# A change to a kernel

A Trainium2 kernel in Tile for eight cores. Each change is traced through the code before it is run; then its result is given, and at the end why.

## The inputs

From the reference program:

~~~python
kernel_name = 'mk_decoder_preln_d1_seqx_r4_3567b8'
~~~

The reference program's inputs, by name, type and shape, before any split over the cores:

~~~text
x: bfloat16 [64, 256, 256]
ctx_1024: bfloat16 [64, 120, 256]
L0_attn_W: bfloat16 [768, 256]
L0_attn_b: bfloat16 [768]
L0_xattn_Wq: bfloat16 [256, 256]
L0_xattn_Wkv: bfloat16 [32, 256]
L0_xattn_Wc: bfloat16 [256, 256]
L0_ffn_W_router: bfloat16 [256, 4]
L0_ffn_W1: bfloat16 [4, 256, 1024]
L0_ffn_b1: bfloat16 [4, 1024]
L0_ffn_Wo: bfloat16 [1024, 256]
L0_ffn_bo: bfloat16 [256]
L0_ffn_ln_gamma: bfloat16 [256]
L0_ffn_ln_beta: bfloat16 [256]
~~~

## The kernel

This version passes the check below. Parts that the changes do not touch are left out, as marked.

~~~python
from concourse import bass, mybir
from concourse.masks import make_identity
from concourse.kernels.custom_comms.mesh import tile_mesh_allgather_device
BF = mybir.dt.bfloat16
F32 = mybir.dt.float32
ALU = mybir.AluOpType
ACTF = mybir.ActivationFunctionType
AX = mybir.AxisListType
GROUPS = [list(range(8))]
NB = 8
M = 120
SCALE = 0.25
NEG = -1.0e30
EARLY = 2
LIMIT_SELF = 3600.0 / 540
LIMIT_CROSS = 3600.0 * 16 / 270
def input_shard_spec():
    return {}
class Consts:
    pass
def load_consts(tc, nc, ins, cp, wp):
    c = Consts()
    c.ident = cp.tile([128, 128], BF, name="ident")
    make_identity(nc, c.ident[:])
    c.w_raw = wp.tile([128, 6, 256], BF, name="w_raw")
    nc.scalar.dma_start(out=c.w_raw[:], in_=ins["L0_attn_W"][:, :].rearrange("(i p) c -> p i c", p=128))
    brow = wp.tile([1, 512], BF, name="brow")
# ... lines 28 to 30 left out
    c.wq_raw = wp.tile([128, 2, 256], BF, name="wq_raw")
    nc.scalar.dma_start(out=c.wq_raw[:], in_=ins["L0_xattn_Wq"][:, :].rearrange("(i p) c -> p i c", p=128))
    c.wkv_raw = wp.tile([32, 256], BF, name="wkv_raw")
    nc.scalar.dma_start(out=c.wkv_raw[:], in_=ins["L0_xattn_Wkv"][:, :])
    c.wc_raw = wp.tile([128, 2, 256], BF, name="wc_raw")
    nc.scalar.dma_start(out=c.wc_raw[:], in_=ins["L0_xattn_Wc"][:, :].rearrange("(i p) c -> p i c", p=128))
    c.wr = cp.tile([128, 2, 4], BF, name="wr")
    c.rows = wp.tile([1, 2, 256], BF, name="rows")
    c.bo = cp.tile([128, 256], BF, name="bo")
    nc.gpsimd.memset(c.bo[:], 0.0)
    c.w1 = cp.tile([128, 4, 2, 1024], BF, name="w1")
    c.wo = cp.tile([128, 8, 256], BF, name="wo")
    c.b1 = cp.tile([128, 1024], BF, name="b1")
    nc.gpsimd.memset(c.b1[:], 0.0)
    c.ohT = [cp.tile([128, 256], BF, name=f"ohT{i}") for i in range(NB)]
    for i in range(NB):
        nc.gpsimd.memset(c.ohT[i][:], 0.0)
    c.sel = cp.tile([128, 4, 128], BF, name="sel")
    c.ones = cp.tile([128, 256], BF, name="ones")
    nc.vector.memset(c.ones[:], 1.0)
    c.kz = [cp.tile([128, 2, 8, 256], BF, name=f"kz{i}") for i in range(3)]
    nc.vector.memset(c.kz[0][:], 0.0)
    c.prio = cp.tile([128, 2, 4], F32, name="prio")
    for e in range(4):
        nc.gpsimd.memset(c.prio[:, :, e:e + 1], float(4 - e))
    c.mhalf = cp.tile([128, 2], F32, name="mhalf")
    nc.gpsimd.memset(c.mhalf[:], -0.5)
    c.eps = cp.tile([128, 2], F32, name="eps")
    nc.gpsimd.memset(c.eps[:, 0:1], 1e-5)
    nc.gpsimd.memset(c.eps[:, 1:2], 0.0)
    c.wkeo = cp.tile([128, 2, 2, 4, 32], BF, name="wkeo")
    nc.gpsimd.memset(c.wkeo[:], 0.0)
    return c
def load_late(nc, ins, c):
    nc.sync.dma_start(out=c.wr[:], in_=ins["L0_ffn_W_router"][:, :].rearrange("(k p) e -> p k e", p=128))
    nc.sync.dma_start(out=c.rows[:, 0, :], in_=ins["L0_ffn_ln_gamma"][:].unsqueeze(0))
    nc.sync.dma_start(out=c.rows[:, 1, :], in_=ins["L0_ffn_ln_beta"][:].unsqueeze(0))
    nc.sync.dma_start(out=c.bo[0:1, :], in_=ins["L0_ffn_bo"][:].unsqueeze(0))
    nc.sync.dma_start(out=c.b1[0:4, :], in_=ins["L0_ffn_b1"][:, :])
def load_w1(nc, ins, c, e):
    nc.sync.dma_start(out=c.w1[:, e, :, :], in_=ins["L0_ffn_W1"][e, :, :].rearrange("(k p) i -> p k i", p=128))
    if e == 3:
        nc.sync.dma_start(out=c.wo[:], in_=ins["L0_ffn_Wo"][:, :].rearrange("(i p) o -> p i o", p=128))
def transposed_weight(nc, ps, c, dst, src, lo, hi, act=False):
    for i in range(lo, hi):
        pt = ps.tile([128, 2, 128], BF, tag="mm", name="wt_ps")
        for k in range(2):
            nc.tensor.transpose(pt[:, k, :], src[:, i, k * 128:(k + 1) * 128], c.ident[:])
        if act and i % 2:
            nc.scalar.copy(out=dst[:, :, i * 128:(i + 1) * 128], in_=pt[:])
        else:
            nc.vector.tensor_copy(out=dst[:, :, i * 128:(i + 1) * 128], in_=pt[:])
def prep_biases(nc, cp, ps, c):
    c.wT = cp.tile([128, 2, 768], BF, name="wT")
    c.bqv = cp.tile([128, 2], F32, name="bqv")
    pt = ps.tile([128, 2, 1], F32, tag="mm", name="bq_ps")
    for i in range(2):
        nc.tensor.matmul(pt[:, i, :], lhsT=c.brow[:, i * 128:(i + 1) * 128], rhs=c.ones[0:1, 0:1], start=True, stop=True)
    nc.vector.tensor_copy(out=c.bqv[:], in_=pt[:, :, 0])
    c.bvb = cp.tile([128, 2, 256], F32, name="bvb")
    pb = ps.tile([128, 2, 256], F32, tag="mm", name="bv_ps")
    for j in range(2):
        nc.tensor.matmul(pb[:, j, :], lhsT=c.ones[0:1, 0:128], rhs=c.brow[:, 256:512], start=True, stop=True)
    nc.vector.tensor_copy(out=c.bvb[:], in_=pb[:])
def prep_xattn_weights(nc, cp, ps, c):
    c.wqT = cp.tile([128, 2, 256], BF, name="wqT")
    transposed_weight(nc, ps, c, c.wqT, c.wq_raw, 0, 2)
    c.wcT = cp.tile([128, 2, 256], BF, name="wcT")
    transposed_weight(nc, ps, c, c.wcT, c.wc_raw, 0, 2)
    c.wkvT = cp.tile([128, 2, 32], BF, name="wkvT")
    pt = ps.tile([128, 2, 32], BF, tag="mm", name="wkvt_ps")
# ... lines 102 to 108 left out
def prep_late(nc, cp, ps, c):
    for e in range(4):
        nc.gpsimd.tensor_copy(out=c.sel[:, e, :], in_=c.ident[:, e:e + 1].to_broadcast([128, 128]))
    c.gb = cp.tile([128, 2, 256], F32, name="gb")
    gps = ps.tile([128, 2, 256], F32, tag="mm", name="gb_ps")
    nc.tensor.matmul(gps[:], lhsT=c.ones[0:1, 0:128], rhs=c.rows[:], start=True, stop=True)
    nc.vector.tensor_copy(out=c.gb[:], in_=gps[:])
def ln_stats(nc, wk, x, tag):
    st = wk.tile([128, 2, 6], F32, tag=tag + "st", name="ln_st")
    mv = wk.tile([128, 2, 2], F32, tag=tag + "mv", name="ln_mv")
    for j in range(2):
        nc.vector.bn_stats(out=st[:, j, :], in_=x[:, j, :])
        nc.vector.bn_aggr(out=mv[:, j, :], in_=st[:, j, :])
    return mv
def rstd_act(nc, wk, c, mv, tag, ret=False):
    r = wk.tile([128, 2], F32, tag=tag + "rs", name="rs")
    nc.scalar.activation(out=r[:], in_=mv[:, :, 1], func=ACTF.Ln, bias=c.eps[:, 0:1])
    last = nc.scalar.activation(out=r[:], in_=r[:], func=ACTF.Exp, scale=-0.5)
    return (r, last) if ret else r
def rstd_pool(nc, wk, c, mv, eps, tag):
    r = wk.tile([128, 2], F32, tag=tag + "rs", name="rs")
    nc.vector.tensor_scalar(out=r[:], in0=mv[:, :, 1], scalar1=eps, scalar2=None, op0=ALU.add)
    nc.gpsimd.tensor_tensor(out=r[:], in0=r[:], in1=c.mhalf[:], op=ALU.pow)
    return r
def ln_apply(eng, x, mv, r, out):
    for j in range(2):
        eng.tensor_scalar(out=out[:, j, :], in0=x[:, j, :], scalar1=mv[:, j, 0:1], scalar2=r[:, j:j + 1],
                          op0=ALU.subtract, op1=ALU.mult)
def transpose_tokens(nc, wk, ps, c, src, tag, bufs=None):
    pt = ps.tile([128, 2, 256], BF, tag="mm", name="tt_ps")
    for j in range(2):
        for k in range(2):
            nc.tensor.transpose(pt[:, k, j * 128:(j + 1) * 128], src[:, j, k * 128:(k + 1) * 128], c.ident[:])
    dst = wk.tile([128, 2, 256], BF, tag=tag, name=tag, bufs=bufs)
    nc.vector.tensor_copy(out=dst[:], in_=pt[:])
    return dst
def normalize_half(nc, wk, pv, out):
    r = wk.tile([128, 2, 8, 1], F32, tag="nh_r", name="nh_r")
    nc.vector.reciprocal(out=r[:], in_=pv[:, :, :, 16:17])
    nc.vector.tensor_tensor(out=out.rearrange("p j (h d) -> p j h d", h=8), in0=pv[:, :, :, 0:16],
                            in1=r[:].to_broadcast([128, 2, 8, 16]), op=ALU.mult)
class Phase1:
    def __init__(self, nc, wk, pst, ps, c, xin, cin, x1, x2, st):
        self.nc, self.wk, self.pst, self.ps, self.c = nc, wk, pst, ps, c
        self.xin, self.cin, self.x1, self.x2, self.st = xin, cin, x1, x2, st
        self.d = [{} for _ in range(NB)]
        self.steps = []
    def at(self, slot, prio, fn, *a):
        self.steps.append((slot, prio, len(self.steps), fn, a))
    def plan(self):
        for b in range(NB):
            t = 12 * b
            if b > 0:
                offs = (1, 2, 3, 4, 5, 6, 8) if b == 1 else (t - 20, t - 19, t - 15, t - 13, t - 12, t - 10, t - 9)
                fns = (self.p_stats, self.p_rstd, self.p_apply, self.p_trans, self.p_q, self.p_k, self.p_v)
                for o, fn in zip(offs, fns):
                    self.at(o, 5, fn, b)
            for m in range(2):
                for i in range(4):
                    s0 = t + 6 * m + i
                    self.at(s0 - 1, 0, self.a_s, b, m, i)
                    self.at(s0, 1, self.a_exp, b, m, i)
                    self.at(s0 + 2, 2, self.a_pv, b, m, i)
                self.at(t + 6 * m + 6, 3, self.a_norm, b, m)
            u = t + 12
            self.at(t + 7, 6, self.ctx_kvt, b)
            self.at(t + 10, 6, self.ctx_mk, b)
            self.at(u + 1, 4, self.b_stats, b)
            self.at(u + 2, 4, self.b_rstd, b)
            self.at(u + 3, 4, self.b_apply, b)
            self.at(u + 4, 4, self.b_trans, b)
            self.at(u + 5, 4, self.b_q, b)
            self.at(u + 6, 4, self.b_pick, b)
            self.at(u + 9, 3, self.b_count, b)
            for m in range(2):
                for i in range(2):
                    s0 = u + 10 + 6 * m + i
                    self.at(s0 - 1, 0, self.l_s, b, m, i)
                    self.at(s0, 1, self.l_exp, b, m, i)
                    self.at(s0 + 1, 2, self.l_pv, b, m, i)
                self.at(u + 10 + 6 * m + 3, 3, self.l_norm, b, m)
            w = u + 20
            self.at(w, 4, self.o_trans, b)
            self.at(w + 1, 4, self.o_proj, b)
            self.at(w + 2, 4, self.r_stats, b)
            self.at(w + 3, 4, self.r_rstd, b)
            self.at(w + 4, 4, self.r_apply, b)
            self.at(w + 5, 4, self.r_trans, b)
            self.at(w + 7, 7, self.r_logits, b)
            self.at(w + 9, 7, self.r_onehot, b)
    def run(self):
        for _, _, _, fn, a in sorted(self.steps, key=lambda e: e[:3]):
            fn(*a)
    def p_stats(self, b):
        self.d[b]["mv"] = ln_stats(self.nc, self.wk, self.xin[b], "a")
    def p_rstd(self, b):
        self.d[b]["r"] = rstd_act(self.nc, self.wk, self.c, self.d[b]["mv"], "a")
    def p_apply(self, b):
        d = self.d[b]
        d["xn"] = self.wk.tile([128, 2, 256], BF, tag="xna", name="xna", bufs=2)
        ln_apply(self.nc.vector, self.xin[b], d["mv"], d["r"], d["xn"])
    def p_trans(self, b):
        d = self.d[b]
        d["xnT"] = transpose_tokens(self.nc, self.wk, self.ps, self.c, d["xn"], "xnTa", 2)
    def p_q(self, b):
        self.p_qk(b, 0)
    def p_k(self, b):
        self.p_qk(b, 1)
    def p_qk(self, b, which):
        nc, c, d = self.nc, self.c, self.d[b]
        xnT = d["xnT"]
        pq = self.ps.tile([128, 2, 256], F32, tag="mm", name="pq")
        for m in range(2):
            for k in range(2):
# ... lines 223 to 225 left out
        if which == 0:
            d["q"] = self.wk.tile([128, 2, 256], BF, tag="qT", name="qT")
            nc.vector.tensor_tensor(out=d["q"][:], in0=pq[:], in1=c.bqv[:].unsqueeze(2).to_broadcast([128, 2, 256]),
                                    op=ALU.add)
        else:
            kz = d["kz"] = c.kz[b % 3]
            kT = self.wk.tile([128, 2, 256], BF, tag="kT", name="kT", bufs=2)
            nc.vector.tensor_copy(out=kT[:], in_=pq[:])
            for h in range(8):
                eng = nc.scalar if b == 0 and h % 2 else nc.sync
                eng.dma_start(out=kz[16 * h:16 * h + 16, :, h, :], in_=kT[16 * h:16 * h + 16, :, :])
    def p_v(self, b):
        nc, c, d = self.nc, self.c, self.d[b]
        xnT = d["xnT"]
        v = d["v"] = self.wk.tile([128, 2, 16, 17], BF, tag="v", name="v")
        nc.gpsimd.memset(v[:, :, :, 16:17], 1.0)
        pvv = self.ps.tile([128, 2, 256], F32, tag="mm", name="pvv")
        for s in range(2):
            for k in range(2):
                nc.tensor.matmul(pvv[:, s, :], lhsT=xnT[:, k, s * 128:(s + 1) * 128], rhs=c.wT[:, k, 512:768],
                                 start=(k == 0), stop=(k == 1))
        nc.vector.tensor_tensor(out=v[:, :, :, 0:16], in0=pvv[:].rearrange("p s (h d) -> p s h d", h=16),
                                in1=c.bvb[:].rearrange("p s (h d) -> p s h d", h=16), op=ALU.add)
    def a_s(self, b, m, i):
        nc, d = self.nc, self.d[b]
        kz, q = d["kz"], d["q"]
        sp = d["sp", m, i] = self.ps.tile([128, 2, 512], F32, tag="S", name="sp")
        for e in range(2):
            h = i * 2 + e
            nc.tensor.matmul(sp[:, e, 128:384], lhsT=kz[:, m, h, 0:128], rhs=q[:, m, 0:256], start=True, stop=True)
            nc.tensor.matmul(sp[:, e, 0:128], lhsT=kz[:, m, h, 128:256], rhs=q[:, m, 128:256], start=True, stop=True)
    def a_exp(self, b, m, i):
        nc, d = self.nc, self.d[b]
        sp = d.pop(("sp", m, i))
        pT = d["pT", m, i] = self.wk.tile([128, 2, 3, 128], BF, tag="pT", name="pT", bufs=5)
        nc.scalar.activation(out=pT[:].rearrange("p h b t -> p h (b t)"), in_=sp[:, :, 0:384], func=ACTF.Exp,
                             scale=SCALE)
        nc.gpsimd.affine_select(out=pT[:, :, 0:2, :], in_=pT[:, :, 0:2, :], pattern=[[0, 2], [0, 2], [1, 128]],
                                compare_op=ALU.is_ge, fill=0.0, base=0, channel_multiplier=-1)
    def a_pv(self, b, m, i):
        nc, d = self.nc, self.d[b]
        if i == 0:
            d["pva"] = self.ps.tile([128, 2, 8, 17], F32, tag="pv", name="pva")
        pv, v = d["pva"], d["v"]
        pT = d.pop(("pT", m, i))
        for gi in range(2):
            hl = i * 2 + gi
            h = m * 8 + hl
            nc.tensor.matmul(pv[:, 0, hl, :], lhsT=pT[:, gi, 1, :], rhs=v[:, 0, h, :], start=True, stop=True)
            nc.tensor.matmul(pv[:, 1, hl, :], lhsT=pT[:, gi, 2, :], rhs=v[:, 0, h, :], start=True, stop=False)
            nc.tensor.matmul(pv[:, 1, hl, :], lhsT=pT[:, gi, 0, :], rhs=v[:, 1, h, :], start=False, stop=True)
    def a_norm(self, b, m):
        nc, d = self.nc, self.d[b]
        at = self.wk.tile([128, 2, 128], F32, tag="at", name="at", bufs=2)
        normalize_half(nc, self.wk, d["pva"], at[:])
        if m == 0:
            self.x1[b] = self.wk.tile([128, 2, 256], F32, tag="x1", name="x1", bufs=4)
        cs = slice(m * 128, m * 128 + 128)
        nc.gpsimd.tensor_tensor(out=self.x1[b][:, :, cs], in0=at[:], in1=self.xin[b][:, :, cs], op=ALU.add)
    def ctx_kvt(self, b):
        nc, c, d, ctx = self.nc, self.c, self.d[b], self.cin[:, b, :]
        pt = self.ps.tile([128, 2, M], BF, tag="mm", name="ct_ps")
        for k in range(2):
            nc.tensor.transpose(pt[:, k, :], ctx[:, k * 128:(k + 1) * 128], c.ident[0:M, 0:M])
        d["kvT"] = self.wk.tile([128, 2, M], BF, tag="kvT", name="kvT")
        nc.vector.tensor_copy(out=d["kvT"][:], in_=pt[:])
    def ctx_mk(self, b):
        nc, c, d = self.nc, self.c, self.d[b]
        kvT = d["kvT"]
        mk = d["mk"] = self.wk.tile([128, 2, M], BF, tag="mk", name="mk")
        pm = self.ps.tile([128, 2 * M + 16], F32, tag="mm", name="mk_ps")
        for eo in range(2):
            for k in range(2):
                nc.tensor.matmul(pm[:, eo * M:(eo + 1) * M], lhsT=c.wkeo[:, k, eo, :, :].rearrange("p g d -> p (g d)"),
                                 rhs=kvT[:, k, :], start=(k == 0), stop=(k == 1))
        for k in range(2):
            nc.tensor.matmul(pm[0:M, 2 * M:2 * M + 16], lhsT=kvT[:, k, :], rhs=c.wkvT[:, k, 16:32], start=(k == 0),
                             stop=(k == 1))
        nc.vector.tensor_copy(out=mk[:], in_=pm[:, 0:2 * M].rearrange("p (e m) -> p e m", e=2))
        nc.gpsimd.tensor_tensor(out=self.bound.sq[:, b, :], in0=mk[0:16, 0, :], in1=mk[0:16, 0, :], op=ALU.mult)
        d["vx"] = self.wk.tile([M, 17], F32, tag="vx", name="vx")
        nc.gpsimd.memset(d["vx"][:, 16:17], 1.0)
        nc.vector.tensor_copy(out=d["vx"][:, 0:16], in_=pm[0:M, 2 * M:2 * M + 16])
    def b_stats(self, b):
        self.d[b]["mv"] = ln_stats(self.nc, self.wk, self.x1[b], "b")
    def b_rstd(self, b):
        self.d[b]["r"] = rstd_act(self.nc, self.wk, self.c, self.d[b]["mv"], "b")
    def b_apply(self, b):
        d = self.d[b]
        d["xn"] = self.wk.tile([128, 2, 256], BF, tag="xnb", name="xnb", bufs=2)
        ln_apply(self.nc.vector, self.x1[b], d["mv"], d["r"], d["xn"])
    def b_trans(self, b):
        d = self.d[b]
        d["xnT"] = transpose_tokens(self.nc, self.wk, self.ps, self.c, d["xn"], "xnTb")
    def b_q(self, b):
        nc, c, d = self.nc, self.c, self.d[b]
        xnT = d["xnT"]
        pq = self.ps.tile([128, 2, 256], F32, tag="mm", name="pq2")
        for m in range(2):
            for k in range(2):
                nc.tensor.matmul(pq[:, m, :], lhsT=c.wqT[:, k, m * 128:(m + 1) * 128], rhs=xnT[:, k, :],
                                 start=(k == 0), stop=(k == 1))
        d["qT"] = self.wk.tile([128, 2, 256], BF, tag="qT2", name="qT2")
        nc.scalar.copy(out=d["qT"][:], in_=pq[:])
    def b_pick(self, b):
        nc, wk, d = self.nc, self.wk, self.d[b]
        qT, kvT = d["qT"], d["kvT"]
        sc = self.ps.tile([128, 2, M], F32, tag="mm", name="sc")
# ... lines 334 to 337 left out
        mx = wk.tile([128, 2, 1], F32, tag="xmx", name="xmx")
        nc.vector.reduce_max(out=mx[:], in_=sc[:], axis=AX.X)
        oh = d["oh"] = wk.tile([128, 2, M], BF, tag="xoh", name="xoh")
        nc.vector.tensor_tensor(out=oh[:], in0=sc[:], in1=mx[:].to_broadcast([128, 2, M]), op=ALU.is_equal)
        nm = wk.tile([128, 2, 1], F32, tag="xnm", name="xnm")
        nc.vector.reduce_sum(out=nm[:], in_=oh[:], axis=AX.X)
        nrb = d["nrb"] = wk.tile([128, 2, 1], BF, tag="xnrb", name="xnrb")
        with nc.allow_low_precision(reason="1/ties is a reciprocal of a small integer"):
            nc.vector.reciprocal(out=nrb[:], in_=nm[:])
    def b_count(self, b):
        nc, d = self.nc, self.d[b]
        cn = self.ps.tile([M, 1], F32, tag="mm", name="cn")
        for j in range(2):
            nc.tensor.matmul(cn[:], lhsT=d["oh"][:, j, :], rhs=d["nrb"][:, j, :], start=(j == 0), stop=(j == 1))
        d["vc"] = self.wk.tile([M, 17], BF, tag="vc", name="vc")
        nc.vector.tensor_scalar(out=d["vc"][:], in0=d["vx"][:], scalar1=cn[:], scalar2=None, op0=ALU.mult)
    def l_s(self, b, m, i):
        nc, d = self.nc, self.d[b]
        sp = d["lp", m, i] = self.ps.tile([M, 2, 2, 256], F32, tag="S", name="lp")
        for eo in range(2):
            for gi in range(2):
                rows = slice(32 * (i * 2 + gi), 32 * (i * 2 + gi) + 32)
                nc.tensor.matmul(sp[:, gi, eo, :], lhsT=d["mk"][rows, eo, :], rhs=d["qT"][rows, m, :], start=True,
                                 stop=True)
    def l_exp(self, b, m, i):
        nc, d = self.nc, self.d[b]
        sp = d.pop(("lp", m, i))
        pT = d["pX", m, i] = self.wk.tile([M, 4, 256], BF, tag="pX", name="pX")
        self.last = nc.scalar.activation(out=pT[:].rearrange("p h t -> p (h t)"), in_=sp[:].rearrange("p a b t -> p (a b t)"),
                             func=ACTF.Exp, scale=SCALE)
    def l_pv(self, b, m, i):
        nc, d = self.nc, self.d[b]
        if i == 0:
            d["pvb"] = self.ps.tile([128, 2, 8, 17], F32, tag="pv", name="pvb")
        pT = d.pop(("pX", m, i))
        for hh in range(4):
            for j in range(2):
                nc.tensor.matmul(d["pvb"][:, j, i * 4 + hh, :], lhsT=pT[:, hh, j * 128:(j + 1) * 128], rhs=d["vc"][:],
                                 start=True, stop=True)
    def l_norm(self, b, m):
        d = self.d[b]
        if m == 0:
            d["ao"] = self.wk.tile([128, 2, 256], BF, tag="ao", name="ao", bufs=2)
        normalize_half(self.nc, self.wk, d["pvb"], d["ao"][:, :, m * 128:m * 128 + 128])
    def o_trans(self, b):
        d = self.d[b]
        d["aoT"] = transpose_tokens(self.nc, self.wk, self.ps, self.c, d["ao"], "aoT", 2)
    def o_proj(self, b):
        nc, c, d = self.nc, self.c, self.d[b]
        py = self.ps.tile([128, 2, 256], F32, tag="mm", name="py")
        for j in range(2):
            for k in range(2):
                nc.tensor.matmul(py[:, j, :], lhsT=d["aoT"][:, k, j * 128:(j + 1) * 128], rhs=c.wcT[:, k, :],
                                 start=(k == 0), stop=(k == 1))
        self.x2[b] = self.wk.tile([128, 2, 256], F32, tag="x2", name="x2", bufs=2)
        nc.vector.tensor_tensor(out=self.x2[b][:], in0=py[:], in1=self.x1[b][:], op=ALU.add)
    def r_stats(self, b):
        self.d[b]["mv"] = ln_stats(self.nc, self.wk, self.x2[b], "c")
    def r_rstd(self, b):
        self.d[b]["r"] = rstd_pool(self.nc, self.wk, self.c, self.d[b]["mv"], 1e-5, "c")
    def r_apply(self, b):
        d = self.d[b]
        d["xn3"] = self.wk.tile([128, 2, 256], BF, tag="xn3", name="xn3", bufs=NB)
        ln_apply(self.nc.vector, self.x2[b], d["mv"], d["r"], d["xn3"])
        d["y"] = self.wk.tile([128, 2, 256], F32, tag="y", name="y", bufs=NB)
        self.nc.gpsimd.tensor_tensor(out=d["y"][:], in0=self.x2[b][:],
                                     in1=self.c.gb[:, 1:2, :].to_broadcast([128, 2, 256]), op=ALU.add)
    def r_trans(self, b):
        d = self.d[b]
        d["xnT3"] = transpose_tokens(self.nc, self.wk, self.ps, self.c, d["xn3"], "xnTc", NB)
    def r_logits(self, b):
        nc, wk, ps, c, d = self.nc, self.wk, self.ps, self.c, self.d[b]
        xn, xnT = d["xn3"], d["xnT3"]
        lg = ps.tile([128, 2, 4], F32, tag="mm", name="lg")
        for j in range(2):
            for k in range(2):
                nc.tensor.matmul(lg[:, j, :], lhsT=xnT[:, k, j * 128:(j + 1) * 128], rhs=c.wr[:, k, :],
                                 start=(k == 0), stop=(k == 1))
        mx = wk.tile([128, 2, 1], F32, tag="rmx", name="rmx")
        nc.vector.reduce_max(out=mx[:], in_=lg[:], axis=AX.X)
        eq = wk.tile([128, 2, 4], F32, tag="req", name="req")
        nc.vector.tensor_tensor(out=eq[:], in0=lg[:], in1=mx[:].to_broadcast([128, 2, 4]), op=ALU.is_equal)
        nc.vector.tensor_tensor(out=eq[:], in0=eq[:], in1=c.prio[:], op=ALU.mult)
        nc.vector.reduce_max(out=mx[:], in_=eq[:], axis=AX.X)
        oh = d["roh"] = wk.tile([128, 2, 4], BF, tag="roh", name="roh")
        nc.vector.tensor_tensor(out=oh[:], in0=eq[:], in1=mx[:].to_broadcast([128, 2, 4]), op=ALU.is_equal)
    def r_onehot(self, b):
        nc, c, d = self.nc, self.c, self.d[b]
        pt = self.ps.tile([4, 256], BF, tag="mm", name="oht_ps")
        for j in range(2):
            nc.tensor.transpose(pt[:, j * 128:(j + 1) * 128], d["roh"][:, j, :], c.ident[:])
        nc.vector.tensor_copy(out=c.ohT[b][0:4, :], in_=pt[:])
        self.st[b].extend([d["xn3"], d["xnT3"], d["y"]])
class Phase2:
    def __init__(self, tc, nc, wk, ps, c, st, last, send):
        self.tc, self.nc, self.wk, self.ps, self.c, self.st, self.last, self.send = tc, nc, wk, ps, c, st, last, send
        self.d = [{} for _ in range(NB)]
    def prep(self, b):
        nc, c, wk, d = self.nc, self.c, self.wk, self.d[b]
        xnT, ohT = self.st[b][1], c.ohT[b]
        mb = wk.tile([128, 4, 256], BF, tag="mb", name="mb", bufs=2)
        for e2 in range(2):
            pm = self.ps.tile([128, 2, 256], F32, tag="mm", name="mb_ps")
            for e in range(2):
                nc.tensor.matmul(pm[:, e, :], lhsT=c.sel[:, e2 * 2 + e, :], rhs=ohT[:], start=True, stop=True)
            nc.vector.tensor_copy(out=mb[:, e2 * 2:e2 * 2 + 2, :], in_=pm[:])
        xm = d["xm"] = wk.tile([128, 2, 4, 256], BF, tag="xm", name="xm", bufs=2)
        for k in range(2):
            eng = nc.gpsimd if k == 0 else nc.vector
            eng.tensor_tensor(out=xm[:, k, :, :], in0=mb[:],
                              in1=xnT[:, k, :].unsqueeze(1).to_broadcast([128, 4, 256]), op=ALU.mult)
    def hidden(self, b, half):
        nc, c, d = self.nc, self.c, self.d[b]
        if half == 0:
            d["hp"] = self.wk.tile([128, 8, 256], BF, tag="hp", name="hp", bufs=3)
        hp, ohT = d["hp"], c.ohT[b]
        ph = self.ps.tile([128, 4, 256], F32, tag="S", name="ph")
        for ii in range(4):
            self.chunk(d, ohT, ph, ii, half * 4 + ii)
        with self.tc.issue_after(self.last().ins):
            for q in range(2):
                i = half * 4 + q * 2
                nc.scalar.activation(out=hp[:, i:i + 2, :], in_=ph[:, q * 2:q * 2 + 2, :], func=ACTF.Gelu)
    def quarter(self, b, q):
        nc, c, d = self.nc, self.c, self.d[b]
        if q == 0:
            d["hp"] = self.wk.tile([128, 8, 256], BF, tag="hp", name="hp", bufs=3)
        if q % 2 == 0:
            self.ph = self.ps.tile([128, 4, 256], F32, tag="S", name="ph")
        for ii in range(q % 2 * 2, q % 2 * 2 + 2):
            self.chunk(d, c.ohT[b], self.ph, ii, q // 2 * 4 + ii)
        if q % 2:
            nc.scalar.copy(out=d["hp"][:, q * 2 - 2:q * 2 + 2, :], in_=self.ph[:])
    def chunk(self, d, ohT, ph, ii, i):
        nc, c, xm = self.nc, self.c, d["xm"]
        for k in (1, 0):
            for e in range(4):
                nc.tensor.matmul(ph[:, ii, :], lhsT=c.w1[:, e, k, i * 128:(i + 1) * 128], rhs=xm[:, k, e, :],
                                 start=(e == 0 and k == 1), stop=False)
        nc.tensor.matmul(ph[:, ii, :], lhsT=c.b1[:, i * 128:(i + 1) * 128], rhs=ohT[:], start=False, stop=True)
    def gelu(self, b):
        hp = self.d[b]["hp"]
        with self.tc.issue_after(self.last().ins):
            for h in range(2):
                s = hp[:, h * 4:h * 4 + 4, :]
                self.nc.scalar.activation(out=s, in_=s, func=ACTF.Gelu)
    def out(self, b):
        nc, c, wk, hp = self.nc, self.c, self.wk, self.d[b]["hp"]
        xn, y = self.st[b][0], self.st[b][2]
        py = self.ps.tile([128, 2, 256], F32, tag="pv", name="fy")
        for j in range(2):
            for i in range(8):
                nc.tensor.matmul(py[:, j, :], lhsT=hp[:, i, j * 128:(j + 1) * 128], rhs=c.wo[:, i, :],
                                 start=(i == 0), stop=False)
            nc.tensor.matmul(py[:, j, :], lhsT=c.ones[:, 0:128], rhs=c.bo[:], start=False, stop=False)
            nc.tensor.matmul(py[:, j, :], lhsT=c.ident[:], rhs=xn[:, j, :], start=False, stop=True)
        mv = ln_stats(nc, wk, py, "d")
        r = rstd_pool(nc, wk, c, mv, 1e-12, "d")
        z = wk.tile([128, 2, 256], F32, tag="z", name="z", bufs=2)
        ln_apply(nc.vector, py, mv, r, z)
        nc.vector.tensor_tensor(out=z[:], in0=z[:], in1=c.gb[:, 0:1, :].to_broadcast([128, 2, 256]), op=ALU.mult)
        xo = wk.tile([128, 2, 256], BF, tag="xo", name="xo", bufs=2)
        nc.vector.tensor_tensor(out=xo[:], in0=z[:], in1=y[:], op=ALU.add)
        self.send(b, xo)
def slow_layer_norm(nc, wk, c, x, out, eps, tag):
    st = wk.tile([128, 2, 6], F32, tag="ln_st", name="ln_st")
    mv = wk.tile([128, 2, 2], F32, tag="ln_mv", name="ln_mv")
    for j in range(2):
        nc.vector.bn_stats(out=st[:, j, :], in_=x[:, j, :])
        nc.vector.bn_aggr(out=mv[:, j, :], in_=st[:, j, :])
    rs = wk.tile([128, 2], F32, tag="ln_rs", name="ln_rs")
    nc.gpsimd.tensor_scalar(out=rs[:], in0=mv[:, :, 1], scalar1=eps, scalar2=None, op0=ALU.add)
    nc.gpsimd.tensor_tensor(out=rs[:], in0=rs[:], in1=c.mhalf[:], op=ALU.pow)
    for j in range(2):
        nc.vector.tensor_scalar(out=out[:, j, :], in0=x[:, j, :], scalar1=mv[:, j, 0:1], scalar2=rs[:, j:j + 1],
                                op0=ALU.subtract, op1=ALU.mult)
def slow_normalize_heads(nc, wk, pv, out):
    r = wk.tile([128, 16, 1], F32, tag="nh_r", name="nh_r")
    nc.vector.reciprocal(out=r[:], in_=pv[:, :, 16:17])
    nc.vector.tensor_tensor(out=out.rearrange("p (h d) -> p h d", h=16), in0=pv[:, :, 0:16],
                            in1=r[:].to_broadcast([128, 16, 16]), op=ALU.mult)
def slow_softmax_rows(nc, wk, ps, c, s_ps, n, tag):
    mx = wk.tile([128, 1], F32, tag="sm_mx", name="sm_mx")
    nc.vector.reduce_max(out=mx[:], in_=s_ps[:, 0:n], axis=AX.X)
    nb = wk.tile([128, 1], F32, tag="sm_nb", name="sm_nb")
    nc.vector.tensor_scalar(out=nb[:], in0=mx[:], scalar1=-SCALE, scalar2=None, op0=ALU.mult)
    p = wk.tile([128, 256], BF, tag="sm_p", name="sm_p")
    nc.scalar.activation(out=p[:, 0:n], in_=s_ps[:, 0:n], func=ACTF.Exp, bias=nb[:], scale=SCALE)
    return p
def slow_self_attn(nc, wk, ps, c, x, x1):
    xn = wk.tile([128, 2, 256], BF, tag="xn", name="xn")
    slow_layer_norm(nc, wk, c, x, xn, 1e-5, "a")
    xnT = transpose_tokens(nc, wk, ps, c, xn, "xnT")
    qT = wk.tile([128, 2, 256], BF, tag="qT", name="qT")
    kE = wk.tile([128, 2, 256], BF, tag="kE", name="kE")
    kO = wk.tile([128, 2, 256], BF, tag="kO", name="kO")
    for which in range(2):
        pq = ps.tile([128, 2, 256], F32, tag="mm", name="pq")
# ... lines 536 to 540 left out
        if which == 0:
            nc.vector.tensor_tensor(out=qT[:], in0=pq[:], in1=c.bqv[:].unsqueeze(2).to_broadcast([128, 2, 256]),
                                    op=ALU.add)
        else:
            nc.vector.tensor_scalar(out=kE[:], in0=pq[:], scalar1=c.me[:], scalar2=None, op0=ALU.mult)
            nc.vector.tensor_scalar(out=kO[:], in0=pq[:], scalar1=c.mo[:], scalar2=None, op0=ALU.mult)
    v = wk.tile([128, 2, 16, 17], BF, tag="v", name="v")
    nc.gpsimd.memset(v[:, :, :, 16:17], 1.0)
    pvv = ps.tile([128, 2, 256], F32, tag="mm", name="pvv")
# ... lines 550 to 555 left out
    pv = [ps.tile([128, 16, 17], F32, tag="pv", name=f"pv{j}") for j in range(2)]
    for hp in range(8):
        m, g = hp // 4, hp % 4
        rows = slice(32 * g, 32 * g + 32)
        pT = wk.tile([128, 2, 3, 128], BF, tag="pT", name="pT")
        for eo in range(2):
            kk = kE if eo == 0 else kO
            for j in range(2):
                n = 128 * (j + 1)
                sp = ps.tile([128, 512], F32, tag="S", name="spt")
                nc.tensor.matmul(sp[:, 0:n], lhsT=qT[rows, m, j * 128:(j + 1) * 128], rhs=kk[rows, m, 0:n],
                                 start=True, stop=True)
                nc.vector.tensor_tensor(out=sp[:, n - 128:n], in0=sp[:, n - 128:n], in1=c.triadd[:], op=ALU.add)
                p = slow_softmax_rows(nc, wk, ps, c, sp, n, "a")
                pt = ps.tile([128, 2, 128], BF, tag="mm", name="pt_ps")
                for s in range(j + 1):
                    nc.tensor.transpose(pt[:, s, :], p[:, s * 128:(s + 1) * 128], c.ident[:])
                if j == 0:
                    nc.vector.tensor_copy(out=pT[:, eo, 1, :], in_=pt[:, 0, :])
                else:
                    nc.vector.tensor_copy(out=pT[:, eo, 2, :], in_=pt[:, 0, :])
                    nc.vector.tensor_copy(out=pT[:, eo, 0, :], in_=pt[:, 1, :])
        for eo in range(2):
            h = hp * 2 + eo
            nc.tensor.matmul(pv[0][:, h, :], lhsT=pT[:, eo, 1, :], rhs=v[:, 0, h, :], start=True, stop=True)
            nc.tensor.matmul(pv[1][:, h, :], lhsT=pT[:, eo, 2, :], rhs=v[:, 0, h, :], start=True, stop=False)
            nc.tensor.matmul(pv[1][:, h, :], lhsT=pT[:, eo, 0, :], rhs=v[:, 1, h, :], start=False, stop=True)
    for j in range(2):
        at = wk.tile([128, 256], F32, tag="at", name="at")
        slow_normalize_heads(nc, wk, pv[j], at[:])
        nc.gpsimd.tensor_tensor(out=x1[:, j, :], in0=at[:], in1=x[:, j, :], op=ALU.add)
def slow_ctx_prep(nc, wk, ps, c, ctx):
    pt = ps.tile([128, 2, M], BF, tag="mm", name="ct_ps")
    for k in range(2):
        nc.tensor.transpose(pt[:, k, :], ctx[:, k * 128:(k + 1) * 128], c.ident[0:M, 0:M])
    kvT = wk.tile([128, 2, M], BF, tag="kvT", name="kvT")
    nc.vector.tensor_copy(out=kvT[:], in_=pt[:])
    mk = wk.tile([128, 2, M], BF, tag="mk", name="mk")
    pm = ps.tile([128, 2, M], F32, tag="mm", name="mk_ps")
    for eo in range(2):
        for k in range(2):
            nc.tensor.matmul(pm[:, eo, :], lhsT=c.wkeo[:, k, eo, :, :].rearrange("p g d -> p (g d)"), rhs=kvT[:, k, :],
                             start=(k == 0), stop=(k == 1))
    nc.vector.tensor_copy(out=mk[:], in_=pm[:])
    vx = wk.tile([M, 17], F32, tag="vx", name="vx")
    nc.gpsimd.memset(vx[:, 16:17], 1.0)
    pm2 = ps.tile([M, 16], F32, tag="mm", name="mv_ps")
# ... lines 603 to 606 left out
def slow_cross_attn(nc, wk, ps, c, x1, x2, prep):
    kvT, mk, vx = prep
    xn = wk.tile([128, 2, 256], BF, tag="xn", name="xn2")
    slow_layer_norm(nc, wk, c, x1, xn, 1e-5, "b")
    xnT = transpose_tokens(nc, wk, ps, c, xn, "xnT")
    pq = ps.tile([128, 2, 256], F32, tag="mm", name="pq2")
# ... lines 613 to 616 left out
    qT = wk.tile([128, 2, 256], BF, tag="qT2", name="qT2")
    nc.vector.tensor_copy(out=qT[:], in_=pq[:])
    sc = ps.tile([128, 2, M], F32, tag="mm", name="sc")
# ... lines 620 to 623 left out
    mx = wk.tile([128, 2, 1], F32, tag="xmx", name="xmx")
    nc.vector.reduce_max(out=mx[:], in_=sc[:], axis=AX.X)
    oh = wk.tile([128, 2, M], BF, tag="xoh", name="xoh")
    nc.vector.tensor_tensor(out=oh[:], in0=sc[:], in1=mx[:].to_broadcast([128, 2, M]), op=ALU.is_equal)
    nm = wk.tile([128, 2, 1], F32, tag="xnm", name="xnm")
    nc.vector.reduce_sum(out=nm[:], in_=oh[:], axis=AX.X)
    nr = wk.tile([128, 2, 1], F32, tag="xnr", name="xnr")
    nc.vector.reciprocal(out=nr[:], in_=nm[:])
    nrb = wk.tile([128, 2, 1], BF, tag="xnrb", name="xnrb")
    nc.vector.tensor_copy(out=nrb[:], in_=nr[:])
    cn = ps.tile([M, 1], F32, tag="mm", name="cn")
    for j in range(2):
        nc.tensor.matmul(cn[:], lhsT=oh[:, j, :], rhs=nrb[:, j, :], start=(j == 0), stop=(j == 1))
    vc = wk.tile([M, 17], BF, tag="vc", name="vc")
    nc.vector.tensor_scalar(out=vc[:], in0=vx[:], scalar1=cn[:], scalar2=None, op0=ALU.mult)
    cr = ps.tile([1, M], F32, tag="mm", name="cr")
    for j in range(2):
        nc.tensor.matmul(cr[:], lhsT=nrb[:, j, :], rhs=oh[:, j, :], start=(j == 0), stop=(j == 1))
    pen = wk.tile([1, M], BF, tag="pen", name="pen")
    nc.vector.tensor_scalar(out=pen[:], in0=cr[:], scalar1=0.0, scalar2=NEG, op0=ALU.is_equal, op1=ALU.mult)
    pp = ps.tile([128, M], F32, tag="mm", name="pen_ps")
    nc.tensor.matmul(pp[:], lhsT=c.ones[0:1, 0:128], rhs=pen[:], start=True, stop=True)
    penb = wk.tile([128, M], F32, tag="penb", name="penb")
    nc.vector.tensor_copy(out=penb[:], in_=pp[:])
    pv = [ps.tile([128, 16, 17], F32, tag="pv", name=f"xpv{j}") for j in range(2)]
    for hq in range(4):
        m = hq // 2
        pT = wk.tile([M, 4, 256], BF, tag="pX", name="pX")
        for hh in range(4):
            g = (hq % 2) * 2 + hh // 2
            rows = slice(32 * g, 32 * g + 32)
            for j in range(2):
                sp = ps.tile([128, 512], F32, tag="S", name="lpt")
                nc.tensor.matmul(sp[:, 0:M], lhsT=qT[rows, m, j * 128:(j + 1) * 128], rhs=mk[rows, hh % 2, :],
                                 start=True, stop=True)
                nc.vector.tensor_tensor(out=sp[:, 0:M], in0=sp[:, 0:M], in1=penb[:], op=ALU.add)
                p = slow_softmax_rows(nc, wk, ps, c, sp, M, "x")
                pt = ps.tile([M, 128], BF, tag="mm", name="px_ps")
                nc.tensor.transpose(pt[:], p[:, 0:M], c.ident[:])
                nc.vector.tensor_copy(out=pT[:, hh, j * 128:(j + 1) * 128], in_=pt[:])
        for hh in range(4):
            for j in range(2):
                nc.tensor.matmul(pv[j][:, hq * 4 + hh, :], lhsT=pT[:, hh, j * 128:(j + 1) * 128], rhs=vc[:],
                                 start=True, stop=True)
    ao = wk.tile([128, 2, 256], BF, tag="ao", name="ao", bufs=2)
    for j in range(2):
        slow_normalize_heads(nc, wk, pv[j], ao[:, j, :])
    aoT = transpose_tokens(nc, wk, ps, c, ao, "aoT")
    py = ps.tile([128, 2, 256], F32, tag="mm", name="py")
# ... lines 673 to 677 left out
def slow_ffn_dense(nc, wk, ps, c, x2, xo):
    xn = wk.tile([128, 2, 256], BF, tag="xn3", name="xn3")
    slow_layer_norm(nc, wk, c, x2, xn, 1e-5, "c")
    xnT = transpose_tokens(nc, wk, ps, c, xn, "xnT")
    lg = ps.tile([128, 2, 4], F32, tag="mm", name="lg")
# ... lines 683 to 686 left out
    mx = wk.tile([128, 2, 1], F32, tag="rmx", name="rmx")
    nc.vector.reduce_max(out=mx[:], in_=lg[:], axis=AX.X)
    eq = wk.tile([128, 2, 4], F32, tag="req", name="req")
# ... lines 690 to 692 left out
    oh = wk.tile([128, 2, 4], F32, tag="roh", name="roh")
    nc.vector.tensor_tensor(out=oh[:], in0=eq[:], in1=mx[:].to_broadcast([128, 2, 4]), op=ALU.is_equal)
    ohb = wk.tile([128, 2, 4], BF, tag="rohb", name="rohb")
    nc.vector.tensor_copy(out=ohb[:], in_=oh[:])
    pt = ps.tile([4, 256], BF, tag="mm", name="oht_ps")
    for j in range(2):
        nc.tensor.transpose(pt[:, j * 128:(j + 1) * 128], ohb[:, j, :], c.ident[:])
    ohT = wk.tile([4, 256], BF, tag="ohT", name="ohT")
    nc.vector.tensor_copy(out=ohT[:], in_=pt[:])
    xmT = wk.tile([128, 4, 2, 256], BF, tag="xmT", name="xmT")
    for j in range(2):
        xm = wk.tile([128, 4, 256], BF, tag="xm", name="xm")
# ... lines 705 to 707 left out
        pt = ps.tile([128, 8, 128], BF, tag="mm", name="xm_ps")
# ... lines 709 to 713 left out
    hT = wk.tile([128, 8, 256], BF, tag="hT", name="hT")
    for i2 in range(4):
        ph = ps.tile([128, 2, 256], F32, tag="S", name="ph")
        for ii in range(2):
            i = i2 * 2 + ii
            for e in range(4):
                for k in range(2):
                    nc.tensor.matmul(ph[:, ii, :], lhsT=c.w1[:, e, k, i * 128:(i + 1) * 128], rhs=xmT[:, e, k, :],
                                     start=(e == 0 and k == 0), stop=False)
            nc.tensor.matmul(ph[:, ii, :], lhsT=c.b1[0:4, i * 128:(i + 1) * 128], rhs=ohT[:], start=False, stop=True)
        nc.scalar.activation(out=hT[:, i2 * 2:i2 * 2 + 2, :], in_=ph[:], func=ACTF.Gelu)
    py = ps.tile([128, 2, 256], F32, tag="mm", name="fy")
    for j in range(2):
        for i in range(8):
            nc.tensor.matmul(py[:, j, :], lhsT=hT[:, i, j * 128:(j + 1) * 128], rhs=c.wo[:, i, :],
                             start=(i == 0), stop=False)
        nc.tensor.matmul(py[:, j, :], lhsT=c.ones[0:1, 0:128], rhs=c.bo[0:1, :], start=False, stop=True)
    y = wk.tile([128, 2, 256], F32, tag="y", name="y")
    nc.vector.tensor_tensor(out=y[:], in0=py[:], in1=xn[:], op=ALU.add)
    z = wk.tile([128, 2, 256], F32, tag="z", name="z")
# ... lines 734 to 739 left out
def slow_path(tc, nc, x, ctx, out, c):
# ... lines 741 to 744 left out
    ):
        pidx = sc.tile([128, 1], mybir.dt.int32, name="pidx")
        nc.gpsimd.iota(pidx[:], pattern=[[0, 1]], base=0, channel_multiplier=1)
        podd = sc.tile([128, 1], mybir.dt.int32, name="podd")
        nc.vector.tensor_single_scalar(podd[:], pidx[:], 16, op=ALU.bitwise_and)
        c.mo = sc.tile([128, 1], F32, name="mo")
        nc.vector.tensor_scalar(out=c.mo[:], in0=podd[:], scalar1=1.0 / 16, scalar2=None, op0=ALU.mult)
        c.me = sc.tile([128, 1], F32, name="me")
        nc.vector.tensor_scalar(out=c.me[:], in0=podd[:], scalar1=-1.0 / 16, scalar2=1.0, op0=ALU.mult, op1=ALU.add)
        c.triadd = sc.tile([128, 128], F32, name="triadd")
# ... lines 755 to 757 left out
        with tc.For_i(0, 64, 1) as i:
            xb = wk.tile([128, 2, 256], BF, name="xb")
            nc.sync.dma_start(out=xb[:], in_=x[bass.ds(i, 1), :, :].rearrange("b (j p) c -> p (b j) c", p=128))
            cb = wk.tile([M, 256], BF, name="cb")
            nc.sync.dma_start(out=cb[:], in_=ctx[bass.ds(i, 1), :, :].rearrange("b m c -> m (b c)"))
            x1 = wk.tile([128, 2, 256], F32, name="sx1")
            x2 = wk.tile([128, 2, 256], F32, name="sx2")
            xo = wk.tile([128, 2, 256], BF, name="sxo")
            prep = slow_ctx_prep(nc, wk, ps, c, cb)
            slow_self_attn(nc, wk, ps, c, xb, x1)
            slow_cross_attn(nc, wk, ps, c, x1, x2, prep)
            slow_ffn_dense(nc, wk, ps, c, x2, xo)
            nc.sync.dma_start(out=out[bass.ds(i, 1), :, :].rearrange("b (j p) c -> p (b j) c", p=128), in_=xo[:])
class Bound:
    def __init__(self, nc, cp, wk, ps, c):
        self.nc, self.cp, self.wk, self.ps, self.c = nc, cp, wk, ps, c
        self.sums = cp.tile([128, 4, 2], F32, name="bsums")
        self.sq = cp.tile([16, NB, M], BF, name="mksq")
        self.k2 = cp.tile([1, 2], F32, name="k2")
        self.bd = cp.tile([128, 128], F32, name="bd")
    def corners(self):
        nc = self.nc
        self.e = e = self.wk.tile([8, 128], BF, tag="be", name="be", bufs=1)
        nc.gpsimd.memset(e[:], 1.0)
        nc.gpsimd.affine_select(out=e[:], in_=e[:], pattern=[[1, 128]], compare_op=ALU.is_ge, fill=0.0, base=0,
                                channel_multiplier=-16)
        nc.gpsimd.affine_select(out=e[:], in_=e[:], pattern=[[-1, 128]], compare_op=ALU.is_ge, fill=0.0, base=15,
                                channel_multiplier=16)
    def blocks(self):
        nc, e = self.nc, self.e
        pb = self.ps.tile([128, 128], F32, tag="mm", name="bd_ps")
        nc.tensor.matmul(pb[:], lhsT=e[:], rhs=e[:], start=True, stop=True)
        nc.vector.tensor_copy(out=self.bd[:], in_=pb[:])
    def gram(self, i):
        nc, c = self.nc, self.c
        w = c.wqT if i == 2 else c.wT
        o = i * 256 if i < 2 else 0
        g = self.ps.tile([128, 2, 128], F32, tag="mm", name="gram")
        for m in range(2):
# ... lines 797 to 799 left out
        t = self.wk.tile([128, 2, 128], F32, tag="bt", name="bt", bufs=1)
        nc.vector.tensor_tensor(out=t[:], in0=g[:], in1=self.bd[:].unsqueeze(1).to_broadcast([128, 2, 128]),
                                op=ALU.mult)
        nc.vector.reduce_sum(out=self.sums[:, i, :], in_=t[:], axis=AX.X, apply_absolute_value=True)
    def keys(self, half):
        nc = self.nc
        p = self.ps.tile([1, 4, M], F32, tag="mm", name="k2_ps")
        nc.tensor.matmul(p[:], lhsT=self.c.ones[0:16, 0:1], rhs=self.sq[:, half * 4:half * 4 + 4, :], start=True,
                         stop=True)
        nc.vector.reduce_max(out=self.k2[:, half:half + 1], in_=p[:].rearrange("p b m -> p (b m)"), axis=AX.X)
    def fold(self):
        nc, wk, c = self.nc, self.wk, self.c
        nc.vector.tensor_copy(out=self.sums[:, 3, :], in_=c.bqv[:])
        r = wk.tile([128, 4, 1], BF, tag="br", name="br", bufs=1)
        nc.vector.reduce_max(out=r[:], in_=self.sums[:], axis=AX.X, apply_absolute_value=True)
        p = self.ps.tile([1, 4, 128], F32, tag="mm", name="br_ps")
        for i in range(4):
            nc.tensor.matmul(p[:, i, :], lhsT=r[:, i, :], rhs=c.ident[:], start=True, stop=True)
        m = self.m = wk.tile([1, 4, 1], F32, tag="bm", name="bm", bufs=1)
        nc.vector.reduce_max(out=m[:], in_=p[:], axis=AX.X)
    def decide(self, flag):
        nc, wk, m = self.nc, self.wk, self.m
        nc.gpsimd.memset(flag[:], 0.0)
        sq, sk, sx, mb = (m[:, i, :] for i in range(4))
        nc.vector.tensor_tensor(out=mb, in0=mb, in1=mb, op=ALU.mult)
        nc.vector.scalar_tensor_tensor(out=mb, in0=sq, scalar=270.0 / 16, in1=mb, op0=ALU.mult, op1=ALU.add)
        nc.vector.tensor_tensor(out=mb, in0=mb, in1=sk, op=ALU.mult)
        k = wk.tile([1, 1], F32, tag="bk", name="bk", bufs=1)
        nc.vector.reduce_max(out=k[:], in_=self.k2[:], axis=AX.X)
        nc.vector.tensor_tensor(out=k[:], in0=k[:], in1=sx, op=ALU.mult)
        nc.vector.tensor_scalar(out=mb, in0=mb, scalar1=LIMIT_SELF, scalar2=None, op0=ALU.is_le)
        nc.vector.tensor_scalar(out=k[:], in0=k[:], scalar1=LIMIT_CROSS, scalar2=None, op0=ALU.is_le)
        nc.vector.tensor_tensor(out=k[:], in0=k[:], in1=mb, op=ALU.mult)
        nc.vector.tensor_scalar(out=flag[0:1, :], in0=k[:].to_broadcast([1, 8]), scalar1=-1.0, scalar2=1.0, op0=ALU.mult,
                                op1=ALU.add)
def kernel(tc, ins, outs):
# ... lines 836 to 838 left out
    with tc.sbuf_pool(name="const", bufs=1) as cp:
        c, flags = fast_path(tc, nc, ins, x, ctx, out, pid, cp)
        top = cp.tile([128, 1], F32, name="top")
        nc.vector.reduce_max(out=top[:], in_=flags[:].rearrange("p r f -> p (r f)"), axis=AX.X)
        topi = cp.tile([128, 1], mybir.dt.int32, name="topi")
# ... lines 844 to 847 left out
def fast_path(tc, nc, ins, x, ctx, out, pid, cp):
# ... lines 849 to 853 left out
    ):
        nc.scalar.preload_act_table_set("natural_log_exp_and_others")
        xin = [cp.tile([128, 2, 256], BF, name=f"xin{b}") for b in range(NB)]
        def load_x(b):
            nc.sync.dma_start(out=xin[b][:], in_=x[bass.ds(pid * NB + b, 1), :, :].rearrange("b (j p) c -> p (b j) c", p=128))
        load_x(0)
        c = load_consts(tc, nc, ins, cp, wp)
        load_x(1)
        cin = cp.tile([M, NB, 256], BF, name="cin")
        nc.sync.dma_start(out=cin[:], in_=ctx[bass.ds(pid * NB, NB), :, :].rearrange("b m c -> m b c"))
        for b in range(2, NB):
            load_x(b)
        load_late(nc, ins, c)
        x1 = [None] * NB
        x2 = [None] * NB
        rr, rh = ([[] for _ in range(NB)] for _ in range(2))
        ph = Phase1(nc, wk, pst, ps, c, xin, cin, x1, x2, rr)
        o = out.rearrange("(r b) (j p) c -> b p r j c", b=NB, p=128)
        def send(b, xo):
            every = c.kz[b % 3][:].rearrange("p m h t -> p (m h t)").rearrange("p (r f) -> p r f", r=8)
            tile_mesh_allgather_device(tc, every, xo[:].rearrange("p j c -> p (j c)"), "R p f -> S p R f",
                                       replica_groups=GROUPS, stream=b % 2)
            for j in range(2):
                nc.sync.dma_start(out=o[b, :, :, j, :], in_=every[:, :, j * 256:(j + 1) * 256])
        ph.bound = bound = Bound(nc, cp, wk, ps, c)
        flag = cp.tile([128, 8], BF, name="flag")
        flags = cp.tile([128, 8, 8], BF, name="flags")
        def check():
            bound.decide(flag)
            tile_mesh_allgather_device(tc, flags[:], flag[:], "R p f -> S p R f", replica_groups=GROUPS, stream=2)
        p2 = Phase2(tc, nc, wk, ps, c, rr, lambda: ph.last, send)
        with tc.manual_schedule(engines={mybir.EngineType.PE, mybir.EngineType.SP}):
            with tc.high_priority():
                ph.p_stats(0)
                ph.p_rstd(0)
                ph.p_apply(0)
                prep_biases(nc, cp, ps, c)
                transposed_weight(nc, ps, c, c.wT, c.w_raw, 0, 4)
                ph.p_trans(0)
                ph.p_qk(0, 1)
                ph.p_qk(0, 0)
                transposed_weight(nc, ps, c, c.wT, c.w_raw, 4, 6)
                ph.p_v(0)
            ph.plan()
            ph.at(-1, 9, nc.gpsimd.memset, c.kz[1][:], 0.0)
            ph.at(4, 9, nc.gpsimd.memset, c.kz[2][:], 0.0)
            ph.at(1, 9, prep_xattn_weights, nc, cp, ps, c)
            ph.at(3, 9, prep_late, nc, cp, ps, c)
            for e in range(4):
                ph.at(8 + 3 * e, 9, load_w1, nc, ins, c, e)
            for b in range(EARLY):
                f = 12 * NB + 12 * b
                ph.at(f - 8 - 4 * b, 8, p2.prep, b)
                for q in range(4):
                    ph.at(f + q, 8, p2.quarter, b, q)
                ph.at(12 * NB + 17, 8, p2.gelu, b)
                ph.at(12 * NB + 19 + b, 8, p2.out, b)
            for b in range(EARLY, NB):
                f = 12 * NB + 18 + 3 * (b - EARLY)
                ph.at(f - 4, 8, p2.prep, b)
                ph.at(f, 8, p2.hidden, b, 0)
                ph.at(f + 1, 8, p2.hidden, b, 1)
                ph.at(f + 4, 8, p2.out, b)
            ph.at(0, 9, bound.corners)
            ph.at(16, 9, bound.blocks)
            for i in range(3):
                ph.at(28 + 12 * i, 9, bound.gram, i)
            g = 12 * NB + 18
            for i in range(2):
                ph.at(g + 2 + i, 9, bound.keys, i)
            ph.at(g + 4, 9, bound.fold)
            ph.at(g + 7, 9, check)
            ph.run()
    return c, flags
~~~

## The check

Each version is built for the chip and then run in the instruction-level simulator with its race detector on. The run must end, and the outputs must be finite and agree with the reference within bounds. A version can fail by a data race, a semaphore race, a deadlock, NaN or inf, wrong values, a read of memory that it has not written, or a refusal by the build. The simulator fills memory that was never written with NaN and refuses most reads of bytes that still belong to an earlier tile. Tile gives a tile its slot at its first write; tiles of one tag take their slots in the order in which the code first writes them, while other ready work may be reordered; a deadlock over slots is found when the kernel is built.

## Change 1, to the kernel above

~~~diff
--- before.py
+++ after.py
@@ -173,21 +173,22 @@
             u = t + 12
             self.at(t + 7, 6, self.ctx_kvt, b)
             self.at(t + 10, 6, self.ctx_mk, b)
-            self.at(u + 1, 4, self.b_stats, b)
-            self.at(u + 2, 4, self.b_rstd, b)
-            self.at(u + 3, 4, self.b_apply, b)
-            self.at(u + 4, 4, self.b_trans, b)
-            self.at(u + 5, 4, self.b_q, b)
-            self.at(u + 6, 4, self.b_pick, b)
-            self.at(u + 9, 3, self.b_count, b)
+            o = (1, 2, 2.5, 3, 4, 5, 6.5) if b == NB - 1 else (1, 2, 3, 4, 5, 6, 9)
+            self.at(u + o[0], 4, self.b_stats, b)
+            self.at(u + o[1], 4, self.b_rstd, b)
+            self.at(u + o[2], 4, self.b_apply, b)
+            self.at(u + o[3], 4, self.b_trans, b)
+            self.at(u + o[4], 4, self.b_q, b)
+            self.at(u + o[5], 4, self.b_pick, b)
+            self.at(u + o[6], 3, self.b_count, b)
+            s1, sm, w = (8, 2, u + 13) if b == NB - 1 else (10, 6, u + 20)
             for m in range(2):
                 for i in range(2):
-                    s0 = u + 10 + 6 * m + i
+                    s0 = u + s1 + sm * m + i
                     self.at(s0 - 1, 0, self.l_s, b, m, i)
                     self.at(s0, 1, self.l_exp, b, m, i)
                     self.at(s0 + 1, 2, self.l_pv, b, m, i)
-                self.at(u + 10 + 6 * m + 3, 3, self.l_norm, b, m)
-            w = u + 20
+                self.at(u + s1 + sm * m + (2 if sm == 2 else 3), 3, self.l_norm, b, m)
             self.at(w, 4, self.o_trans, b)
             self.at(w + 1, 4, self.o_proj, b)
             self.at(w + 2, 4, self.r_stats, b)
@@ -432,7 +433,7 @@
     def __init__(self, tc, nc, wk, ps, c, st, last, send):
         self.tc, self.nc, self.wk, self.ps, self.c, self.st, self.last, self.send = tc, nc, wk, ps, c, st, last, send
         self.d = [{} for _ in range(NB)]
-    def prep(self, b):
+    def prep(self, b, early=False):
         nc, c, wk, d = self.nc, self.c, self.wk, self.d[b]
         xnT, ohT = self.st[b][1], c.ohT[b]
         mb = wk.tile([128, 4, 256], BF, tag="mb", name="mb", bufs=2)
@@ -440,10 +441,10 @@
             pm = self.ps.tile([128, 2, 256], F32, tag="mm", name="mb_ps")
             for e in range(2):
                 nc.tensor.matmul(pm[:, e, :], lhsT=c.sel[:, e2 * 2 + e, :], rhs=ohT[:], start=True, stop=True)
-            nc.vector.tensor_copy(out=mb[:, e2 * 2:e2 * 2 + 2, :], in_=pm[:])
+            (nc.scalar.copy if early else nc.vector.tensor_copy)(out=mb[:, e2 * 2:e2 * 2 + 2, :], in_=pm[:])
         xm = d["xm"] = wk.tile([128, 2, 4, 256], BF, tag="xm", name="xm", bufs=2)
         for k in range(2):
-            eng = nc.gpsimd if k == 0 else nc.vector
+            eng = nc.gpsimd if k == 0 or early else nc.vector
             eng.tensor_tensor(out=xm[:, k, :, :], in0=mb[:],
                               in1=xnT[:, k, :].unsqueeze(1).to_broadcast([128, 4, 256]), op=ALU.mult)
     def hidden(self, b, half):
@@ -902,14 +903,13 @@
             for e in range(4):
                 ph.at(8 + 3 * e, 9, load_w1, nc, ins, c, e)
             for b in range(EARLY):
-                f = 12 * NB + 12 * b
-                ph.at(f - 8 - 4 * b, 8, p2.prep, b)
-                for q in range(4):
-                    ph.at(f + q, 8, p2.quarter, b, q)
-                ph.at(12 * NB + 17, 8, p2.gelu, b)
-                ph.at(12 * NB + 19 + b, 8, p2.out, b)
+                ph.at(12 * NB - 14 + 4 * b, 8, p2.prep, b, True)
+                for q, s in enumerate(((0, 1, 2, 3), (4.5, 5.5, 8.5, 9.5))[b]):
+                    ph.at(12 * NB + s, 8, p2.quarter, b, q)
+                ph.at(12 * NB + 13, 8, p2.gelu, b)
+                ph.at(12 * NB + 13 + b, 8, p2.out, b)
             for b in range(EARLY, NB):
-                f = 12 * NB + 18 + 3 * (b - EARLY)
+                f = 12 * NB + 12 + 3 * (b - EARLY)
                 ph.at(f - 4, 8, p2.prep, b)
                 ph.at(f, 8, p2.hidden, b, 0)
                 ph.at(f + 1, 8, p2.hidden, b, 1)
@@ -918,7 +918,7 @@
             ph.at(16, 9, bound.blocks)
             for i in range(3):
                 ph.at(28 + 12 * i, 9, bound.gram, i)
-            g = 12 * NB + 18
+            g = 12 * NB + 15
             for i in range(2):
                 ph.at(g + 2 + i, 9, bound.keys, i)
             ph.at(g + 4, 9, bound.fold)
~~~

### Trace

1. The diff, in order.
 - `plan`, b-steps: offsets for b=7 become `(1, 2, 2.5, 3, 4, 5, 6.5)`; tags xnb, xnTb, qT2, xmx, xoh, xnrb, vc, and PSUM tag mm.
 - `plan`, l-steps: `s1, sm, w = (8, 2, u + 13)` for b=7; PSUM tags S and pv, SBUF tags pX and ao.
 - `prep(b, early)`: PSUM evacuation by `nc.scalar.copy`, and both k products on GpSimd; tags mm, mb, xm.
 - Early blocks 0 and 1: new slots for prep, gelu and out, and for block 1's quarters; tags S, hp, pv.
 - Blocks 2 to 7: `f` falls from 96+18 to 96+12 plus 3(b-2).
 - Bound: `g` falls to 96+15, moving keys, fold and check.

2. New slots for b=7, with u=96. b_stats is at 97, b_rstd 98, b_apply 98.5, b_trans 99, b_q 100, b_pick 101, b_count 102.5. l_s runs at 103, 104, 105, 106; l_exp at 104 to 107; l_pv at 105 to 108; l_norm at 106 and 108. Then o_trans 109, o_proj 110, r_stats 111, r_rstd 112, r_apply 113, r_trans 114, r_logits 116, r_onehot 118. `sorted(..., key=lambda e: e[:3])` compares slot, prio and a unique index, so fractional slots sort without trouble.

3. Does each b=7 step follow its producers? a_norm(7, 1) is at 84+12=96, before b_stats at 97. ctx_kvt is at 91 and ctx_mk at 94, so `kvT`, `mk` and `vx` exist before b_pick, l_s and b_count. `vc` is written at 102.5 and first read at 105. l_norm(7, 0) at 106 has priority 3, behind l_pv(7, 0, 1) at 106 with priority 2; the m=1 pair at 108 is the same. l_pv(7, 1, 0) rebinds `d["pvb"]` at 107, after the m=0 norm. The dependency chain is intact.

4. Does b=7 overrun block 6 in shared tags? Block 6 has u=84: l_s 93, 94, 99, 100; l_pv 95, 96, 101, 102; l_norm 97, 103. b_q(7) writes qT2 at 100 with priority 4, after l_s(6) at 100 with priority 0. vc(7) at 102.5 follows the last read of vc(6) at 102. ao has two buffers: ao(7) at 106, ao(6) read at 104. x2 has two: x2(7) at 110, while x2(5) was last read at 96. Even with few buffers, these reuses come after the last read in code order.

5. S slots. The pool sizes are in left-out lines of `fast_path`; two slots A and B are taken as the tight case. Can a `ph` left open across two quarters trap PE, whose order is manual?
 - quarter(0, 0) at 96 opens ph and 97 copies it out. quarter(0, 2) opens at 98; l_s(6, 1, 0) at 99 takes the other slot, free since 97. Quarter 3 closes ph at 99, and l_s(6, 1, 1) at 100 takes that slot.
 - quarter(1, 0) at 100.5 takes the slot freed by l_exp(6, 1, 0) at 100, and is copied at 101.5. l_s(7, 0, 0) at 103 uses the slot freed by exp at 101; l_s(7, 0, 1) at 104 uses the one freed at 101.5.
 - quarter(1, 2) at 104.5 takes the slot of lp(0, 0), freed by exp at 104. l_s(7, 1, 0) at 105, priority 0, then needs the slot of lp(0, 1), whose exp is at 105, priority 1, thus later in code.

6. Does that last item form a cycle? l_exp(7, 0, 1) needs lp(0, 1), whose matmuls PE issued at 104, and a pX buffer. With two pX buffers its buffer was read by l_pv(6, 1, 1) at 102. Neither need lies behind the blocked l_s. ScalarE is not in `manual_schedule(engines={PE, SP})`, so the exp can run while PE stands. Then PE passes l_s, l_pv(7, 0, 0) and quarter(1, 3) at 105.5; the copy frees ph, and l_s(7, 1, 1) at 106 takes it. hidden(2, 0) at 108 follows exp at 106; hidden(2, 1) at 109 follows exp at 107. PE loses time, but no circle closes.

7. pX and pv. With two pX buffers, exp(7, 1, 0) at 106 reuses the pX buffer read by l_pv(7, 0, 0) at 105; exp(7, 1, 1) at 107 that of l_pv(7, 0, 1) at 106. For pv: pvb(6, 1) is normed at 103, pvb(7, 0) lives 105 to 106, pvb(7, 1) lives 107 to 108, fy(0) begins at 109. At most one is open at a time in code order.

8. The early prep. Is each operand legal? `nc.scalar.copy` reads `pm` from PSUM and writes bf16 to SBUF; the Trainium skill's PSUM page allows ScalarE reads and bars GpSimd from PSUM. GpSimd here reads only `mb` and `xnT`, both SBUF, and writes `xm` in SBUF. The mask values are 0 and 1, so the copy is exact. Inputs: r_onehot(0) is at 41 and r_onehot(1) at 53, before prep at 82 and 86. `c.sel` comes from prep_late at 3.

9. xm and hp rotation. xm has two: prep(2) at 104 follows quarter(0, 3) at 99; prep(3) at 107 follows quarter(1, 3) at 105.5; prep(4) at 110 follows hidden(2, 1) at 109; prep(7) at 119 follows hidden(5, 1) at 118. hp has three: hp3 at 111 follows out(0) at 109, hp4 at 114 follows out(1) at 110, hp5 at 117 follows out(2) at 112. `self.ph` is one attribute, but its open spans 96-97, 98-99, 100.5-101.5 and 104.5-105.5 do not overlap.

10. Late blocks against routing. prep(6) at 116 needs r_onehot(6): block 6 keeps w=104, so 113. prep(7) at 119 needs r_onehot(7) at 118. Both `st` entries exist then, or Python would fail on an empty list; the margins are 3 and 1 slots.

11. Gelu order. At 109, priority 8, the indices give gelu(0), out(0), gelu(1), then hidden(2, 1); out(1) is at 110. So each hp gets its gelu before out reads it. `self.last()` is evaluated at 108 or later, after l_exp(7, 1, 1) at 107, so it names the final Exp. That Exp depends on nothing after 107 on PE, which closes the question of a loop through `issue_after`.

12. Sends and check. send uses `c.kz[b % 3]`; block 7 uses kz[1] last in a_s at 92, and send(1) comes at 110. Code order is out(4) at 118, then check at 118 with priority 9, the same on all cores, and check has stream 2 of its own. keys at 113 and 114 read `sq`, whose last part comes from ctx_mk(7) at 94; fold at 115 follows the last gram at 52. No line of the collective's body is printed, but its call order stays uniform.

13. Weighing. No new tile or tag appears, so space is unchanged. Left-out pool sizes are the remaining doubt. The riskiest access is l_s(7, 1, 0) at 105 taking an S slot whose release is traced after it; it closes because `l_exp` for (0, 1) needs only matmuls issued at 104 and a pX buffer read by an earlier `l_pv`, and runs on an engine that is free to go first. The forecast is a pass; a slot deadlock is the likeliest alternative.

Verdict before the run: it passes the check (chance of passing: 85 in 100).

### Result

The version passed the check.

## Why change 1 passed

A near version read memory that it had not written, or went out of bounds:

~~~text
concourse.bass_interp.WorkerFailure: Worker process crashed during simulation: 1 (exit code 1), 2 (exit code 1), 3 (exit code 1), 4 (exit code 1), 5 (exit code 1), 6 (exit code 1), 7 (exit code 1), 8 (exit code 1)
Worker 1 raised RuntimeError: Attempt to read data for psum tensor pvb_3253 (id: 268) accessed memory that's potentially conflicting with
- pvb_3077 (line 372, id: 254)
(The other workers' errors are in this exception's `raised`, and on stderr.)
~~~

From that version to this one:

~~~diff
--- before.py
+++ after.py
@@ -189,5 +189,5 @@
                     self.at(s0, 1, self.l_exp, b, m, i)
                     self.at(s0 + 1, 2, self.l_pv, b, m, i)
-                self.at(u + s1 + sm * m + 3, 3, self.l_norm, b, m)
+                self.at(u + s1 + sm * m + (2 if sm == 2 else 3), 3, self.l_norm, b, m)
             self.at(w, 4, self.o_trans, b)
             self.at(w + 1, 4, self.o_proj, b)
~~~

The weakest place is `d["pvb"]`, one dictionary entry that `l_pv` rebinds whenever `i == 0` and `l_norm` reads by name. Block 7 has u=96, `s1, sm` = 8, 2. Its `l_pv` steps fall at 105 and 106 for m=0, then at 107 and 108 for m=1, all with priority 2; `l_norm` has priority 3.

The near version puts `l_norm` for m=0 at 96+8+3=107. The sort places `l_pv` (m=1, i=0) of slot 107 first, so the name already means the new tile, in which only heads 0 to 3 are written. `normalize_half` reads all eight heads. The message shows such a read: `pvb_3253` touched memory conflicting with the older `pvb_3077`. The message does not name the reader, but `l_norm` is the only step in the code that reads a `pvb` tile, and the diff moves only that step of block 7.

`(2 if sm == 2 else 3)` puts the norms at 106 and 108, each behind its own last `l_pv`, and the first ahead of the rebind at 107. For the other blocks `sm` is 6: the norm at u+13 lies between the last m=0 `l_pv` at u+12 and the rebind at u+17, and this spacing protected the kernel before the change.

The deciding rules are the code's sort key and the check's refusal of bytes still belonging to an earlier tile.

On a chip. No chip run of this version is shown, and a pass in the simulator leaves that open.

The trace in hindsight. The forecast was right. Step 3 decided it: "rebinds `d["pvb"]` at 107, after the m=0 norm" names the very order that the near version breaks. Step 7 gives the matching spans, 105 to 106 and 107 to 108.



Step 7's "At most one is open" holds for the tiles it lists. Steps 5 and 6 rested on an assumed two S slots, and step 12 on a collective whose body is not printed. The result settles for the build and the simulator that no slot deadlock and no reported race arises; it does not show the real pool sizes.

To carry over. When a schedule of numbered slots is compressed, recompute for each per-block name the slot and priority of its last read against the step that rebinds it. A tie in slot is decided by priority, so a reader of lower rank sees the new tile.
